# A change to a kernel

A Trainium2 kernel in raw Bass. Each change is traced through the code before it is run; then its result is given, and at the end why.

## The inputs

From the reference program:

~~~python
kernel_name = 'mk_gnn_resnorm_d4_gnn_r32_c984d5'
~~~

The reference program's inputs, by name, type and shape:

~~~text
x: float32 [3125, 32]
src: int32 [100000]
dst: int32 [100000]
edge_type_86: int32 [100000]
L0_gnn_weight: float32 [16, 32, 32]
L0_gnn_w_comp: float32 [86, 16]
L0_gnn_self_loop_weight: float32 [32, 32]
L0_gnn_A1_w: float32 [32, 32]
L0_gnn_A1_b: float32 [32]
L0_gnn_A2_w: float32 [32, 32]
L0_gnn_A2_b: float32 [32]
L0_gnn_rel_emb: float32 [86, 32]
L2_gnn_attn_w: float32 [64]
~~~

## The kernel

This version passes the check below. Parts that the changes do not touch are left out, as marked.

~~~python
from contextlib import ExitStack
from math import sqrt
import concourse.bass as bass
from concourse import mybir
F32, I32 = mybir.dt.float32, mybir.dt.int32
I8, BF16, F16, FP8, U8 = mybir.dt.int8, mybir.dt.bfloat16, mybir.dt.float16, mybir.dt.float8e4, mybir.dt.uint8
ALU, ACT, AX = mybir.AluOpType, mybir.ActivationFunctionType, mybir.AxisListType
P = 128
NODES, FEAT = 3125, 32
BLOCKS = -(-NODES // P)
NODES_PAD = BLOCKS * P
EDGES = 100000
TILES = -(-EDGES // P)
RELS, BASES = 86, 16
ROW = 64
BANK = 512
CHUNKS = [(c, min(BANK, NODES - c)) for c in range(0, NODES, BANK)]
PER_BANK = BANK // ROW
STEPS, ALPHA = 10, 0.1
# ... lines 20 to 24 left out
SLOTS = 4
GROUPS = -(-TILES // SLOTS)
WINDOW = SLOTS * P
GROUPED = GROUPS * WINDOW
PAGE = 20
STARTS = (0, 1, 5, 9)
WIDTH = 11
HOTS = WIDTH + 1
PAIR_DSTS = (8, WIDTH, WIDTH, HOTS)
PAIRS = PAGE * BLOCKS
LINE = 7
LINES = GROUPS // LINE
BATCH = 4
BATCHES = GROUPS // BATCH
AHEAD = 21
SIDES = 14
# ... lines 41 to 49 left out
MIXES = BASES + 1
SCORED = FEAT + 1
REL_COLS = SCORED + BASES
SIDE = RELS + PAGE
PROJ = 2 * FEAT + SCORED
PROJ_AT, PROJ_PER_BANK = 100, 5
assert LINES * LINE == GROUPS == BATCHES * BATCH and PAIRS <= BANK and LINE_ROWS * LINE_GROUPS == GROUPS
ADJ_COLS = BLOCKS * P
ADJ_MAX = 8
PARTS = 2 * FEAT + 1
PART_SCALE = 128.0
SET = 4
SETS = -(-BLOCKS // SET)
SUM_AT = 72
SOFT = FEAT + 1
SOFT_SCALE = 8192.0
SOFT_PER_BANK = 7
# ... lines 67 to 70 left out
DEGREES_BEFORE = (5, 15, 16)
SRC_NORM_MAX, DST_NORM_MAX = 0.945, 100.0
SUM_BANKS = 8 - SET
EARLY = 5 * SET
P_REL, P_SUM, P_MAX, P_SOFT, P_OUTDEG, P_PROP = range(6)
ROWS_GATHERED = {P_REL: 3, P_SUM: 1, P_MAX: 2, P_SOFT: 2, P_OUTDEG: 0, P_PROP: 1}
SUM_COLS = {P_REL: FEAT, P_SUM: FEAT + 1, P_SOFT: FEAT + 1, P_OUTDEG: 1, P_PROP: FEAT}
def rows_of(b):
    return min(P, NODES - b * P)
class Chain:
    def __init__(self, eng, sem):
        self.eng, self.sem, self.count, self.loops = eng, sem, 0, []
    def value(self):
        total = self.count
        for var, per_turn, _, _ in self.loops:
            total = var * per_turn + total
        return total
    def link(self, instruction):
        self.step(instruction)
        self.wait()
# ... lines 91 to 104 left out
    def cut(self, cols, dt=F32, n=P, n0=0):
# ... lines 106 to 111 left out
def gnn(nc, x_pad, edges, src_cols, dst_cols, next_cols, bases, dst_rows_in, rel_rows_in, a1_rows, a2_rows, rel_emb_cols,
         weight, w_comp, w_comp_t, self_loop, a1_t, a2_t, rel_emb, attn_w, out):
    ctx = ExitStack()
    with ctx:
        def sb(name, shape, dt=F32):
            return ctx.enter_context(nc.sbuf_tensor(name, shape, dt))
        def sem(name):
            return ctx.enter_context(nc.semaphore(name))
# ... lines 120 to 129 left out
        work = sb("work", [P, BLOCKS, FEAT])
        stat = sb("stat", [P, 4, BLOCKS])
        src_norm = sb("src_norm", [P, BLOCKS])
# ... lines 133 to 146 left out
        eps = sb("eps", [P, 1])
# ... lines 148 to 156 left out
        adj = adj_words[:, :].bitcast(FP8)[:, 0:BLOCKS * ADJ_COLS].rearrange("p (b n) -> p b n", b=BLOCKS)
# ... lines 158 to 211 left out
        nothing = sweep.cut(BANK, BF16, n=1)
        square_sums = sweep.cut(GROUPS)
        HOT_NO_AT = 7 * BANK + 256
        COUNTS, FETCHED, MIXED, MOVED, SMALL = [bank * BANK for bank in (0, 2, 4, 6, 7)]
        dense = Carver(arena, ARENA)
        parts = dense.cut(2 * BLOCKS * (PARTS + 1), F16).rearrange("p (s b c) -> p s b c", s=2, b=BLOCKS)
        restart = dense.cut(BLOCKS * FEAT).rearrange("p (b f) -> p b f", b=BLOCKS)
        keep, unscale = dense.cut(BLOCKS), dense.cut(BLOCKS)
# ... lines 220 to 223 left out
        by_dst = dense.cut(2 * BLOCKS).rearrange("p (e b) -> p e b", e=2)
        spread_of = dense.cut(4)
        score_row = dense.cut(NODES_PAD)
        scaled = dense.cut(2 * BLOCKS * SOFT).rearrange("p (e b c) -> p e b c", e=2, b=BLOCKS)
        soft_parts = dense.cut(BLOCKS * 4 * SOFT, F16).rearrange("p (b h e c) -> p b h e c", b=BLOCKS, h=2, e=2)
# ... lines 229 to 237 left out
        soft_sums = dense.cut(2 * BLOCKS * SOFT).rearrange("p (e b c) -> p e b c", e=2, b=BLOCKS)
        def soft_at(j):
            return (4 + j // SOFT_PER_BANK) * BANK + j % SOFT_PER_BANK * 2 * SOFT
        def all_at(j):
            return soft_at(j) - 4 * BANK
        ps = ctx.enter_context(nc.psum_tensor("ps", [P, 8 * BANK], F32))
        def ps_block(b, cols, n=P, first_bank=0):
            at = first_bank * BANK + b * ROW
            return ps[0:n, at:at + cols]
        def ps_blocks(cols, b0, b1, n=P):
            return ps[0:n, b0 * ROW:b1 * ROW].rearrange("p (b c) -> p b c", c=ROW)[:, :, 0:cols]
        def proj_at(b):
            return b // PROJ_PER_BANK * BANK + b % PROJ_PER_BANK * PROJ_AT
        def proj_blocks(n, first, last):
            banks = ps[:, n * BANK:n * BANK + PROJ_PER_BANK * PROJ_AT].rearrange("p (b c) -> p b c", c=PROJ_AT)
# ... lines 253 to 258 stand in the diff
        vector_steps = sem("vector_steps")
        src_loaded, edges_loaded = sem("src_loaded"), sem("edges_loaded")
        small_out, small_copied = sem("small_out"), sem("small_copied")
        xT_out, xT_ready = sem("xT_out"), sem("xT_ready")
# ... lines 263 to 283 left out
        flags_counted, flags_summed = sem("flags_counted"), sem("flags_summed")
        dense_steps = sem("dense_steps")
        layer_sums, layer_nodes, layer_copied = sem("layer_sums"), sem("layer_nodes"), sem("layer_copied")
        d_root_in, d_root_out = sem("d_root_in"), sem("d_root_out")
# ... lines 288 to 293 stand in the diff
        soft_parts_ready = sem("soft_parts_ready")
        masks_made, scalar_masks = sem("masks_made"), sem("scalar_masks")
        above_ready, above_used = sem("above_ready"), sem("above_used")
        general_steps = sem("general_steps")
# ... lines 298 to 314 left out
        result_ready, stored = sem("result_ready"), sem("stored")
# ... lines 316 to 320 left out
        nth_sum = {p: n + 1 for n, p in enumerate(summed)}
# ... lines 322 to 333 left out
        def _(sp):
# ... lines 335 to 356 left out
            def run_sweep():
# ... lines 358 to 367 left out
                for g in range(GROUPS):
                    if g % LINE == 0:
# ... lines 370 to 373 left out
                        sp.dma_start(lines[0:RELS, c % 2, :], line_table[0:1, of].to_broadcast([RELS, LINE * WINDOW]))\
                          .then_inc(line_in[c % 2], 16)
                        sp.dma_start(lines[RELS:SIDE, c % 2, :], line_table[1:2, of].to_broadcast([PAGE, LINE * WINDOW]))\
# ... lines 377 to 385 left out
                    store_rows(g)
                sp.wait_ge(rows_paged, 16 * GROUPS)
                sp.dma_start(agg[:, 0:BLOCKS - 1, 0:FEAT], agg_table[0:(BLOCKS - 1) * P, :].rearrange("(b p) f -> p b f", p=P))\
                  .then_inc(agg_loaded, 16)
# ... lines 390 to 398 stand in the diff
                dtable = dst_table.rearrange("(b p) c -> p b c", p=P)
                def load_tiles(base):
                    with sp.Fori(0, TILES) as t:
# ... lines 402 to 412 left out
                with sp.Fori(0, STEPS) as s:
# ... lines 414 to 416 left out
                sp.wait_ge(result_ready, 1)
                sp.dma_start(out.rearrange("(b p) f -> p b f", p=P), x[:]).then_inc(stored, 16)
                sp.wait_ge(stored, 16)
# ... lines 420 to 487 left out
        def _(pe):
            pe.wait_ge(inputs_loaded, 16 * LOADS)
            pe.wait_ge(constants_made, CONSTANTS)
            for b in range(BLOCKS):
                mm = nc.tensor.matmul(ps[0:FEAT, b * P:(b + 1) * P], x[:, b, :], ident[:], start=True, stop=True)
                if b % 4 == 3 or b == BLOCKS - 1:
                    mm.then_inc(xT_out, 1)
# ... lines 495 to 499 left out
            for b in range(BLOCKS):
                if b % 4 == 0:
                    pe.wait_ge(xT_ready, b // 4 + 1)
                mm = nc.tensor.matmul(ps[:, proj_at(b):proj_at(b) + PROJ], xT[:, b * P:(b + 1) * P], a12[:],
                                      start=True, stop=True)
                if b % PROJ_PER_BANK == PROJ_PER_BANK - 1:
                    mm.then_inc(projected, 1)
# ... lines 507 to 509 left out
            def run_sweep():
                pe.wait_ge(sweep_cleared, 1)
                def fetch(g):
# ... lines 513 to 517 left out
                    for k in range(SLOTS):
                        at = FETCHED + g % 2 * BANK + k * REL_COLS
                        e = g % LINE * WINDOW + k * P
                        for j in range(3):
                            mm = nc.tensor.matmul(ps[:, at:at + REL_COLS], lines[:, c % 2, e:e + P], side[:, g % SIDES, j, :],
                                                  start=(j == 0), stop=(j == 2))
                    mm.then_inc(fetched, 1)
                def count(g):
# ... lines 526 to 529 left out
                    for k in range(SLOTS):
                        first, end = STARTS[k], STARTS[k] + min(PAIR_DSTS[k], WIDTH)
                        for d0, d1 in ((first, counted_to), (counted_to, end)):
                            if d1 > d0:
                                mm = nc.tensor.matmul(ps[:, at + d0 * BLOCKS:at + d1 * BLOCKS], row_hot[:, h, k, :],
# ... lines 535 to 537 left out
                    if g + 1 < GROUPS:
# ... lines 539 to 541 left out
                        mm = nc.tensor.matmul(ps[:, to:to + BLOCKS], row_hot[:, h, SLOTS - 1, :],
                                              pair_hot[:, h, SLOTS - 1, WIDTH * BLOCKS:HOTS * BLOCKS], start=True, stop=False)
                    mm.then_inc(pairs_used, 1)
                def sum_mixed(g):
                    pe.wait_ge(mixed_ready, g + 1)
                    at, h, u = MIXED + g % 2 * BANK, g % 2, g % AHEAD
                    for q in range(SLOTS):
                        first = STARTS[q] * MIXES
                        mm = nc.tensor.matmul(ps[q * FEAT:(q + 1) * FEAT, at + first:at + first + WIDTH * MIXES],
                                              xp[:, u, q, 0:FEAT], mixed[:, h, q, 0:WIDTH, :].rearrange("p d m -> p (d m)"),
                                              start=True, stop=True, tile_position=(0, q * FEAT))
                    if g + 1 < GROUPS:
                        if g >= 1:
                            pe.wait_ge(sumsT_copied, g)
                        to, q = MIXED + (g + 1) % 2 * BANK, SLOTS - 1
                        mm = nc.tensor.matmul(ps[q * FEAT:(q + 1) * FEAT, to:to + MIXES], xp[:, u, q, 0:FEAT],
                                              mixed[:, h, q, WIDTH, :], start=True, stop=True, tile_position=(0, q * FEAT))
                    mm.then_inc(mixed_used, 1)
                def times_bases(c):
                    pe.wait_ge(sumsT_copied, (c + 1) * BATCH)
                    pe.wait_ge(moved_copied, c)
                    for m in range(MIXES):
                        mm = nc.tensor.matmul(ps[0:BATCH * PAGE, MOVED:MOVED + FEAT], sumsT[:, c % 2, :, m], mix[:, m, :],
                                              start=(m == 0), stop=(m == MIXES - 1))
                    mm.then_inc(moved_out, 1)
                for bank in range(2):
                    nc.tensor.matmul(ps[:, MIXED + bank * BANK:MIXED + bank * BANK + PAGE * MIXES], nothing[:, 0:P],
# ... lines 569 to 576 left out
                    if g % BATCH == 1 and g > BATCH:
                        times_bases(g // BATCH - 1)
                times_bases(BATCHES - 1)
                pe.wait_ge(flags_counted, 1)
# ... lines 581 to 587 stand in the diff
                            pe.wait_ge(set_read, before + (n - SUM_BANKS + 1))
                        spans = [(0, EARLY), (EARLY, BLOCKS)] if n == 0 else [(0, BLOCKS)]
                        for first, last in spans:
                            for j in blocks:
# ... lines 592 to 598 stand in the diff
                        mm.then_inc(set_summed, 1)
                neighbour_sum(0, 1, PARTS)
                pe.wait_ge(s_dst_ready, 1)
                for b in range(BLOCKS):
                    mm = nc.tensor.matmul(ps[:, b * P:(b + 1) * P], s_dst[:, b:b + 1].to_broadcast([P, P]), ident[:],
                                          start=True, stop=True)
                    if b % 4 == 3 or b == BLOCKS - 1:
                        mm.then_inc(score_row_out, 1)
                def bank_first(j):
                    return j % SOFT_PER_BANK == 0
                def bank_last(j):
# ... lines 610 to 618 stand in the diff
                    all_sums(b)
                pe.wait_ge(score_row_copied, len(CHUNKS))
                pe.wait_ge(soft_parts_ready, 2)
                for b in range(BLOCKS):
                    pe.wait_ge(above_ready, b + 1)
                    for j in range(BLOCKS):
                        for h in range(2):
                            mm = nc.tensor.matmul(ps[:, soft_at(j):soft_at(j) + 2 * SOFT],
                                                  above[:, b % MASKS, j * P:(j + 1) * P],
                                                  soft_parts[:, b, h].rearrange("p e c -> p (e c)"),
                                                  start=(b == 0 and h == 0 and bank_first(j)),
                                                  stop=(b == BLOCKS - 1 and h == 1 and bank_last(j)))
# ... lines 631 to 637 stand in the diff
                    mm = nc.tensor.matmul(ps[0:RELS, c * BANK:(c + 1) * BANK], wc[:], wb[:, c * BANK:(c + 1) * BANK],
                                          start=True, stop=True)
                mm.then_inc(relations_out, 1)
                pe.sem_inc(tile_done, 1)
                def edge_sums(p, tile):
                    cols = SUM_COLS[p]
                    for c, w in CHUNKS:
                        nc.tensor.matmul(ps[0:cols, c:c + w], zeros[:, 0:cols], zeros[:, 0:w], start=True, stop=False)
                    with pe.Fori(0, TILES) as t:
                        pe.wait_ge(tile_ready, t + tile + 1)
                        for c, w in CHUNKS:
                            mm = nc.tensor.matmul(ps[0:cols, c:c + w], val[:, 0:cols], hot[:, c:c + w],
                                                  start=False, stop=False)
                        mm.then_inc(tile_done, 1)
                    for c, w in CHUNKS:
                        mm = nc.tensor.matmul(ps[0:cols, c:c + w], zeros[:, 0:cols], zeros[:, 0:w], start=False, stop=True)
                    mm.then_inc(sums_out, 1)
                def to_nodes(p, nth):
                    pe.wait_ge(sums_copied, nth)
                    cols = SUM_COLS[p]
                    for b in range(BLOCKS):
                        mm = nc.tensor.matmul(ps_block(b, cols, rows_of(b)), aggT[0:cols, b * P:b * P + rows_of(b)],
                                              ident[0:cols, 0:cols], start=True, stop=True)
                    mm.then_inc(nodes_out, 1)
                def top_to_nodes(nth):
                    pe.wait_ge(top_ready, nth)
                    for b in range(BLOCKS):
                        n = rows_of(b)
                        mm = nc.tensor.matmul(ps[0:n, b * P:(b + 1) * P], top_g[:, b * P:b * P + n], ident[:],
                                              start=True, stop=True)
                    mm.then_inc(top_out, 1)
                for p in range(P_PROP):
# ... lines 670 to 673 left out
                    if p == P_REL:
# ... lines 675 to 677 left out
                        for b in range(BLOCKS):
                            mm = nc.tensor.matmul(ps[0:FEAT, b * P:(b + 1) * P], last_row[:, b, 0:FEAT], ident[:],
                                                  start=True, stop=True)
                        mm.then_inc(lastT_out, 1)
                        pe.wait_ge(lastT_ready, 1)
                        for b in range(BLOCKS):
                            mm = nc.tensor.matmul(ps_block(b, FEAT), lastT[:, b * P:(b + 1) * P], sl[:],
                                                  start=True, stop=True)
                        mm.then_inc(current_out, 1)
# ... lines 687 to 694 left out
        def _(act):
# ... lines 696 to 701 left out
            for nth, c in enumerate(range(0, NODES_PAD, BANK)):
                w = min(BANK, NODES_PAD - c)
                act.wait_ge(xT_out, nth + 1)
                a.copy(xT[0:FEAT, c:c + w], ps[0:FEAT, c:c + w]).then_inc(xT_ready, 1)
            for n in range(BLOCKS // PROJ_PER_BANK):
                act.wait_ge(projected, n + 1)
                last = a.copy(q_whole[:, n * PROJ_PER_BANK:(n + 1) * PROJ_PER_BANK, :], proj_blocks(n, 2 * FEAT, PROJ))
            last.then_inc(q_made, 1)
            for n in range(BLOCKS // PROJ_PER_BANK):
                own = slice(n * PROJ_PER_BANK, (n + 1) * PROJ_PER_BANK)
                a.copy(rows[:, own, FEAT:ROW], proj_blocks(n, 0, FEAT))
                last = a.copy(dst_rows[:, own, :], proj_blocks(n, FEAT, 2 * FEAT))
            last.then_inc(rows_made, 1)
            def run_sweep():
                act.wait_ge(sweep_cleared, 1)
                def make_rows(g):
# ... lines 718 to 720 left out
                    for k in range(ROWS_BY_SCALAR):
                        last = a.activation(row_hot[:, h, k, :], row_no[:], ACT.Square, bias=row_f[:, g, k:k + 1], scale=-1.0)
                    last.then_inc(row_distances, 1)
                    act.wait_ge(row_distances, g + 1)
                    hot_rows = row_hot[:, h, 0:ROWS_BY_SCALAR].rearrange("p k v -> p (k v)")
                    a.activation(hot_rows, hot_rows, ACT.Relu, bias=1.0, scale=-1.0).then_inc(row_hot_ready, 1)
# ... lines 727 to 775 left out
            def run_dense():
                def root(nth):
                    act.wait_ge(d_root_in, nth)
                    a.activation(stat[:, 2, :], stat[:, 1, :], ACT.Sqrt, bias=eps[:], scale=1.0 / FEAT)\
                     .then_inc(d_root_out, 1)
# ... lines 781 to 785 left out
                first, second, third = DEGREES_BEFORE
                a.activation(spare[:], eps[:], ACT.Sqrt)
                out_degrees(0, first)
                root(1)
                out_degrees(first, second)
                root(2)
                out_degrees(second, third)
                def copy_score_row(first, last):
                    for c in range(first, last):
# ... lines 795 to 797 left out
                def high_parts(nth, e):
                    act.wait_ge(scaled_ready, nth)
                    a.copy(soft_parts[:, :, 0, e, :], scaled[:, e]).then_inc(high_ready, 1)
                a.activation(spare[:], eps[:], ACT.Exp)
                act.wait_ge(arguments_ready, 1)
                a.activation(by_src[:, 1, :], level, ACT.Exp, scale=SLOPE)
                a.activation(by_src[:, 0, :], level, ACT.Exp).then_inc(factors_ready, 1)
# ... lines 805 to 809 left out
                a.activation(by_dst.rearrange("p e b -> p (e b)"), by_dst.rearrange("p e b -> p (e b)"), ACT.Exp)\
                 .then_inc(factors_ready, 1)
                act.wait_ge(score_row_copied, len(CHUNKS))
                done = third
                for n, b in enumerate(BY_SCALAR):
                    if n >= 2:
                        act.wait_ge(above_ready, BY_SCALAR[n - 2] + 1)
                    a.activation(mask_signs[:, 2 + n % 2, 0:NODES], score_row[:, 0:NODES], ACT.Sign, bias=least[:, b:b + 1],
                                 scale=-1.0).then_inc(scalar_masks, 1)
                    if n >= 1:
                        out_degrees(done, done + 1)
                        done += 1
                out_degrees(done, BLOCKS)
# ... lines 823 to 830 stand in the diff
                    nc.scalar.activation(score_g[:, 1:2], score_g[:, 0:1], ACT.Tanh, scale=1.0 / sqrt(FEAT))\
                       .then_inc(weight_out, 1)
                for n in (1, 2):
                    act.wait_ge(root_in, n)
                    nc.scalar.activation(stat[:, 2, :], stat[:, 1, :], ACT.Sqrt, bias=eps[:], scale=1.0 / FEAT)\
# ... lines 836 to 840 left out
                nc.scalar.activation(stat[:, 2, :], stat[:, 1, :], ACT.Sqrt, bias=eps[:], scale=1.0 / FEAT)\
                   .then_inc(root_out, 1)
                act.wait_ge(root_in, 4)
                nc.scalar.activation(src_norm[:], src_norm[:], ACT.Sqrt).then_inc(root_out, 1)
                nc.scalar.activation(dst_norm[:], dst_norm[:], ACT.Sqrt).then_inc(root_out, 1)
                act.wait_ge(root_in, 5)
                nc.scalar.activation(stat[:, 2, :], stat[:, 1, :], ACT.Sqrt, bias=eps[:], scale=1.0 / FEAT)\
# ... lines 848 to 850 left out
        def _(dve):
# ... lines 852 to 854 left out
            def spread(per_node, cols):
                return per_node.unsqueeze(2).to_broadcast([P, BLOCKS, cols])
            def norm_start(link):
                link(v.tensor_reduce(stat[:, 0, :], x[:], AX.X, ALU.add))
                link(v.tensor_scalar(stat[:, 0, :], stat[:, 0, :], -1.0 / FEAT, None, ALU.mult))
                link(v.tensor_tensor(x[:], x[:], spread(stat[:, 0, :], FEAT), ALU.add))
                link(v.tensor_tensor(work[:], x[:], x[:], ALU.mult))
                link(v.tensor_reduce(stat[:, 1, :], work[:], AX.X, ALU.add))
            def norm_end(link):
                link(v.reciprocal(stat[:, 3, :], stat[:, 2, :]))
                link(v.tensor_tensor(x[:], x[:], spread(stat[:, 3, :], FEAT), ALU.mult))
            def split(link, whole, rest, to):
                link(v.tensor_copy(to[0], whole))
                link(v.tensor_tensor(rest, whole, to[0], ALU.subtract))
# ... lines 869 to 946 left out
            def run_sweep():
# ... lines 948 to 956 left out
                def make_line(g):
# ... lines 958 to 960 left out
                    own = lines[:, c % 2, g % LINE * WINDOW:(g % LINE + 1) * WINDOW]
                    v.tensor_scalar(own, own, side_no[0:SIDE, 1:2], None, ALU.is_equal).then_inc(lines_ready, 1)
# ... lines 963 to 968 left out
                def make_pairs(g):
# ... lines 970 to 972 left out
                    for k in range(SLOTS):
# ... lines 974 to 976 left out
                        last = v.tensor_scalar(pair_hot[:, h, k, 0:n], pair_no[:, 0:n], pair_of[:, g, k:k + 1], None,
                                               ALU.is_equal)
                    last.then_inc(pairs_ready, 1)
# ... lines 980 to 982 left out
                def score_edges(g):
# ... lines 984 to 988 left out
                    v.tensor_reduce(score[:, g % 2, :], product, AX.X, ALU.add).then_inc(score_ready, 1)
                def make_mixed(g):
# ... lines 991 to 994 left out
                    v.tensor_tensor(mixed[:, g % 2, :, :, BASES], next_no_ps.unsqueeze(1).to_broadcast(n),
                                    last_off_1[:, g, :].unsqueeze(2).to_broadcast(n), ALU.is_equal)
                    dve.wait_ge(weight_ready, g + 1)
                    link(v.scalar_tensor_tensor(out=weighted, in0=weight_e[:, g % 2, :].unsqueeze(2)
                                                .to_broadcast([P, SLOTS, HOTS]), scalar=0.0, in1=own_hot,
                                                op0=ALU.max, op1=ALU.mult))
                    n = [P, SLOTS, HOTS, BASES]
                    v.tensor_tensor(mixed[:, g % 2, :, :, 0:BASES],
                                    fetched_of(g)[:, :, SCORED:REL_COLS].unsqueeze(2).to_broadcast(n),
                                    weighted.unsqueeze(3).to_broadcast(n), ALU.mult).then_inc(mixed_ready, 1)
# ... lines 1005 to 1018 left out
                link(v.tensor_reduce(flag_parts[:, 1:2], square_sums, AX.X, ALU.max))
# ... lines 1020 to 1024 left out
            def run_dense():
                chain = Chain(dve, dense_steps)
                link = chain.link
                def layer_norm(nth):
                    norm_start(link)
# ... lines 1030 to 1037 stand in the diff
                    blocks = ps[:, sum_at(n, 0):sum_at(n, 0) + SET * to_next].rearrange("p (k c) -> p k c", c=to_next)
# ... lines 1039 to 1044 stand in the diff
                link(v.memset(all_but_lowest, ALL_BUT_LOWEST))
                link(v.memset(above_words[:, :, -(-NODES // 4):NODE_WORDS], 0))
                link(v.tensor_scalar(work[:], agg[:, :, 0:FEAT], 0.0, None, ALU.max))
                link(v.tensor_tensor(x[:], x[:], work[:], ALU.add))
                layer_norm(1)
                for n in range(SETS):
                    b0, b1 = set_blocks(n)
                    link(v.tensor_scalar(parts[:, 1, b0:b1, HIGH], x[:, b0:b1, :], PART_SCALE, None, ALU.mult))
                    link(v.scalar_tensor_tensor(out=parts[:, 1, b0:b1, LOW], in0=x[:, b0:b1, :], scalar=PART_SCALE,
                                                in1=parts[:, 1, b0:b1, HIGH], op0=ALU.mult, op1=ALU.subtract))
                    dve.sem_inc(parts_ready, 1)
                for n in range(SETS):
                    b0, b1 = set_blocks(n)
                    dve.wait_ge(set_summed, n + 1)
                    link(v.tensor_reduce(work[:, b0:b1, :], both_parts(n), AX.X, ALU.add))
                    link(v.tensor_scalar(dst_norm[:, b0:b1].unsqueeze(2), summed(n, COUNT), 1.0, None, ALU.max))
                    dve.sem_inc(set_read, 1)
                    link(v.scalar_tensor_tensor(out=x[:, b0:b1, :], in0=work[:, b0:b1, :], scalar=1.0 / PART_SCALE,
                                                in1=x[:, b0:b1, :], op0=ALU.mult, op1=ALU.add))
                layer_norm(2)
                def own_scores(half, to):
                    w = attn[:, half * FEAT:(half + 1) * FEAT].unsqueeze(1).to_broadcast([P, BLOCKS, FEAT])
                    link(v.tensor_tensor(work[:], x[:], w, ALU.mult))
                    link(v.tensor_reduce(to, work[:], AX.X, ALU.add))
# ... lines 1069 to 1071 left out
                link(v.tensor_reduce(spread_of[:, 0:1], s_src, AX.X, ALU.max))
# ... lines 1073 to 1075 left out
                link(v.tensor_scalar(level, s_src, spread_of[:, 1:2], None, ALU.subtract))
                link(v.tensor_scalar(by_dst[:, 0, :], s_dst, spread_of[:, 1:2], None, ALU.add))
                link(v.scalar_tensor_tensor(out=top, in0=by_dst[:, 0, :], scalar=SLOPE, in1=by_dst[:, 0, :],
                                            op0=ALU.mult, op1=ALU.max))
                link(v.scalar_tensor_tensor(out=by_dst[:, 1, :], in0=by_dst[:, 0, :], scalar=SLOPE, in1=top,
                                            op0=ALU.mult, op1=ALU.subtract))
                link(v.tensor_tensor(by_dst[:, 0, :], by_dst[:, 0, :], top, ALU.subtract))
                dve.sem_inc(arguments_ready, 1)
                dve.wait_ge(factors_ready, 1)
# ... lines 1085 to 1089 left out
                for nth, e in ((1, 1), (2, 0)):
                    dve.wait_ge(high_ready, nth)
                    link(v.tensor_tensor(soft_parts[:, :, 1, e, :], scaled[:, e], soft_parts[:, :, 0, e, :], ALU.subtract))
# ... lines 1093 to 1122 left out
                link(v.tensor_scalar(src_norm[:], src_count, 1.0, None, ALU.max))
                dve.sem_inc(d_root_in, 1)
                dve.wait_ge(d_root_out, 3)
                link(v.tensor_scalar(unscale, src_norm[:], 1.0 / PART_SCALE, None, ALU.mult))
                link(v.reciprocal(stat[:, 0, :], src_norm[:]))
                link(v.tensor_scalar(src_norm[:], stat[:, 0, :], PART_SCALE, None, ALU.mult))
# ... lines 1129 to 1153 stand in the diff
                    link(v.tensor_copy(parts[:, half, b0:b1, HIGH], work[:, b0:b1, :]))
# ... lines 1155 to 1179 stand in the diff
                def layer_norm(_, roots):
                    norm_start(link)
                    dve.sem_inc(root_in, 1)
                    dve.wait_ge(root_out, roots)
                    norm_end(link)
                def sums_to_nodes(p, nth):
                    cols = SUM_COLS[p]
                    dve.wait_ge(sums_out, nth)
                    for c, w in CHUNKS:
                        link(v.tensor_copy(aggT[0:cols, c:c + w], ps[0:cols, c:c + w]))
                    dve.sem_inc(sums_copied, 1)
                    dve.wait_ge(nodes_out, nth)
                    for b in range(0, BLOCKS, PER_BANK):
                        e = min(b + PER_BANK, BLOCKS - 1)
                        if e > b:
                            link(v.tensor_copy(agg[:, b:e, 0:cols], ps_blocks(cols, b, e)))
                    n = rows_of(BLOCKS - 1)
                    link(v.tensor_copy(agg[0:n, BLOCKS - 1:BLOCKS, 0:cols], ps_blocks(cols, BLOCKS - 1, BLOCKS, n)))
                def top_to_nodes(nth):
                    dve.sem_inc(top_ready, 1)
                    dve.wait_ge(top_out, nth)
                    for b in range(BLOCKS):
                        n = rows_of(b)
                        link(v.tensor_reduce(stat[0:n, 3, b:b + 1], ps[0:n, b * P:(b + 1) * P], AX.X, ALU.max))
# ... lines 1204 to 1210 left out
                link(v.memset(stat[:], 0.0))
# ... lines 1212 to 1215 left out
                for c in range(0, FEAT * FEAT, BANK):
# ... lines 1217 to 1354 left out
                dve.sem_inc(result_ready, 1)
# ... lines 1356 to 1376 left out
    after = np.full((GROUPED,), NOWHERE, np.int32)
# ... lines 1378 to 1406 left out
~~~

## The check

Each version is built for the chip and then run in the instruction-level simulator with its race detector on. The run must end, and the outputs must be finite and agree with the reference within bounds. A version can fail by a data race, a semaphore race, a deadlock, NaN or inf, wrong values, a read of memory that it has not written, or a refusal by the build. The simulator fills memory that was never written with NaN and refuses most reads of bytes that still belong to an earlier tile.

## Change 1, to the kernel above

~~~diff
--- before.py
+++ after.py
@@ -253,6 +253,12 @@
             return banks[:, :, first:last]
         def sum_at(n, k):
             return k * BANK if n == 0 else (SET + (n - 1) % SUM_BANKS) * BANK + k * SUM_AT
+        def first_at(j):
+            return j // SET * BANK + j % SET * ROW
+        def set_blocks(n):
+            return n * SET, min((n + 1) * SET, BLOCKS)
+        soft_chunks = [(b, min(b + SOFT_PER_BANK, BLOCKS)) for b in range(0, BLOCKS, SOFT_PER_BANK)]
+        normed = soft_chunks + [set_blocks(n) for n in range(SETS)]
         inputs_loaded = sem("inputs_loaded")
         constants_made = sem("constants_made")
         cleared = sem("cleared")
@@ -288,6 +294,7 @@
         parts_ready, set_summed, set_read = sem("parts_ready"), sem("set_summed"), sem("set_read")
         degree_out = sem("degree_out")
         range_in, range_out = sem("range_in"), sem("range_out")
+        all_summed, tail_root_in, tail_root_out = sem("all_summed"), sem("tail_root_in"), sem("tail_root_out")
         s_dst_ready, score_row_out, score_row_copied = sem("s_dst_ready"), sem("score_row_out"), sem("score_row_copied")
         arguments_ready, factors_ready = sem("arguments_ready"), sem("factors_ready")
         scaled_ready, high_ready = sem("scaled_ready"), sem("high_ready")
@@ -390,9 +397,11 @@
                 last = rows_of(BLOCKS - 1)
                 sp.dma_start(agg[0:last, BLOCKS - 1, 0:FEAT], agg_table[(BLOCKS - 1) * P:NODES, :]).then_inc(agg_loaded, 16)
             def run_dense():
-                sp.wait_ge(result_ready, 1)
-                sp.dma_start(out.rearrange("(b p) f -> p b f", p=P), x[:]).then_inc(stored, 16)
-                sp.wait_ge(stored, 16)
+                by_block = out.rearrange("(b p) f -> p b f", p=P)
+                for nth, (b0, b1) in enumerate(((0, EARLY), (EARLY, BLOCKS))):
+                    sp.wait_ge(result_ready, nth + 1)
+                    sp.dma_start(by_block[:, b0:b1, :], x[:, b0:b1, :]).then_inc(stored, 16)
+                sp.wait_ge(stored, 32)
             def run_general():
                 sp.dma_start(rel_rows[:, 0:FEAT], rel_emb).then_inc(embedding_in, 16)
                 table = feat_table.rearrange("(b p) c -> p b c", p=P)
@@ -581,7 +590,29 @@
                 nc.tensor.matmul(ps[:, SMALL:SMALL + 1], ones[:], flag_parts[:, 0:1], start=True, stop=True)\
                   .then_inc(flags_summed, 1)
             def run_dense():
+                def first_propagation():
+                    last_block = BLOCKS - 1
+                    def first_products(j, first, last):
+                        for b in range(first, last):
+                            mm = nc.tensor.matmul(ps[:, first_at(j):first_at(j) + 2 * FEAT], adj[:, b, j * P:(j + 1) * P],
+                                                  parts[:, 0, b, 0:2 * FEAT], start=(b == 0 and j % SET == 0),
+                                                  stop=(b == last_block and (j % SET == SET - 1 or j == last_block)))
+                        return mm
+                    first, second = soft_chunks[0][1], soft_chunks[1][1]
+                    pe.wait_ge(parts_ready, SETS + 1)
+                    for j in range(last_block):
+                        first_products(j, 0, first)
+                    pe.wait_ge(parts_ready, SETS + 2)
+                    for j in range(last_block):
+                        first_products(j, first, second)
+                    first_products(last_block, 0, second)
+                    pe.wait_ge(parts_ready, SETS + len(soft_chunks))
+                    for n in range(SETS):
+                        for j in range(*set_blocks(n)):
+                            mm = first_products(j, second, BLOCKS)
+                        mm.then_inc(set_summed, 1)
                 def neighbour_sum(before, half, cols):
+                    parts_before = before if before == 0 else before - SETS + len(soft_chunks)
                     for n in range(SETS):
                         blocks = range(n * SET, min((n + 1) * SET, BLOCKS))
                         if n > SUM_BANKS:
@@ -592,7 +623,7 @@
                                 at = sum_at(n, j % SET)
                                 for b in range(first, last):
                                     if n == 0 and j == 0 and b % SET == 0:
-                                        pe.wait_ge(parts_ready, before + (b // SET + 1))
+                                        pe.wait_ge(parts_ready, parts_before + (b // SET + 1))
                                     mm = nc.tensor.matmul(ps[:, at:at + cols], adj[:, b, j * P:(j + 1) * P],
                                                           parts[:, half, b, 0:cols],
                                                           start=(b == 0), stop=(b == BLOCKS - 1))
@@ -610,9 +641,11 @@
                     return j % SOFT_PER_BANK == SOFT_PER_BANK - 1 or j == BLOCKS - 1
                 def all_sums(b):
                     for j in range(BLOCKS):
-                        nc.tensor.matmul(ps[:, all_at(j):all_at(j) + 2 * SOFT], adj[:, b, j * P:(j + 1) * P],
-                                         soft_parts[:, b, :, 1, :], start=(b == 0 and bank_first(j)),
-                                         stop=(b == BLOCKS - 1 and bank_last(j)))
+                        mm = nc.tensor.matmul(ps[:, all_at(j):all_at(j) + 2 * SOFT], adj[:, b, j * P:(j + 1) * P],
+                                              soft_parts[:, b, :, 1, :], start=(b == 0 and bank_first(j)),
+                                              stop=(b == BLOCKS - 1 and bank_last(j)))
+                    if b == BLOCKS - 1:
+                        mm.then_inc(all_summed, 1)
                 pe.wait_ge(score_row_copied, 4)
                 pe.wait_ge(soft_parts_ready, 1)
                 for b in range(ALL_LEAD):
@@ -631,7 +664,8 @@
                     mm.then_inc(above_used, 1)
                     if b + ALL_LEAD < BLOCKS:
                         all_sums(b + ALL_LEAD)
-                for s in range(STEPS):
+                first_propagation()
+                for s in range(1, STEPS):
                     neighbour_sum((s + 1) * SETS, s % 2, 2 * FEAT)
             def run_general():
                 for c in range(FEAT * FEAT // BANK):
@@ -823,8 +857,10 @@
                 act.wait_ge(d_root_in, 3)
                 a.activation(src_norm[:], src_norm[:], ACT.Sqrt)
                 a.activation(dst_norm[:], dst_norm[:], ACT.Sqrt).then_inc(d_root_out, 1)
-                root(4)
-                root(5)
+                for n, (b0, b1) in enumerate(normed):
+                    act.wait_ge(tail_root_in, n + 1)
+                    a.activation(stat[:, 2, b0:b1], stat[:, 1, b0:b1], ACT.Sqrt, bias=eps[:], scale=1.0 / FEAT)\
+                     .then_inc(tail_root_out, 1)
             def run_general():
                 with act.Fori(0, TILES) as t:
                     act.wait_ge(score_out, t + 1)
@@ -1030,8 +1066,22 @@
                     dve.sem_inc(d_root_in, 1)
                     dve.wait_ge(d_root_out, nth)
                     norm_end(link)
-                def set_blocks(n):
-                    return n * SET, min((n + 1) * SET, BLOCKS)
+                def over(per_node, b0, b1, cols=FEAT):
+                    return per_node[:, b0:b1].unsqueeze(2).to_broadcast([P, b1 - b0, cols])
+                def center(n):
+                    b0, b1 = normed[n]
+                    own = x[:, b0:b1, :]
+                    link(v.tensor_reduce(stat[:, 0, b0:b1], own, AX.X, ALU.add))
+                    link(v.scalar_tensor_tensor(out=own, in0=over(stat[:, 0, :], b0, b1), scalar=-1.0 / FEAT, in1=own,
+                                                op0=ALU.mult, op1=ALU.add))
+                    link(v.tensor_tensor(work[:, b0:b1, :], own, own, ALU.mult))
+                    link(v.tensor_reduce(stat[:, 1, b0:b1], work[:, b0:b1, :], AX.X, ALU.add))
+                    dve.sem_inc(tail_root_in, 1)
+                def scale_rows(n):
+                    b0, b1 = normed[n]
+                    dve.wait_ge(tail_root_out, n + 1)
+                    link(v.reciprocal(stat[:, 3, b0:b1], stat[:, 2, b0:b1]))
+                    link(v.tensor_tensor(x[:, b0:b1, :], x[:, b0:b1, :], over(stat[:, 3, :], b0, b1), ALU.mult))
                 def summed(n, cols):
                     b0, b1 = set_blocks(n)
                     to_next = BANK if n == 0 else SUM_AT
@@ -1039,6 +1089,9 @@
                     return blocks[:, 0:b1 - b0, cols]
                 def both_parts(n):
                     return summed(n, slice(0, 2 * FEAT)).rearrange("p k (h f) -> p k f h", h=2)
+                def first_parts(n):
+                    b0, b1 = set_blocks(n)
+                    return ps[:, first_at(b0):first_at(b0) + (b1 - b0) * ROW].rearrange("p (k h f) -> p k f h", h=2, f=FEAT)
                 HIGH, LOW, COUNT = slice(0, FEAT), slice(FEAT, 2 * FEAT), slice(2 * FEAT, PARTS)
                 dve.wait_ge(agg_loaded, 32)
                 link(v.memset(parts[:, 1, :, COUNT], 1.0))
@@ -1129,25 +1182,39 @@
                 link(v.reciprocal(keep, dst_norm[:]))
                 link(v.scalar_tensor_tensor(out=keep, in0=keep, scalar=1.0 - ALPHA, in1=stat[:, 0, :],
                                             op0=ALU.mult, op1=ALU.mult))
+                positive, total = soft_sums[:, 0], soft_sums[:, 1]
+                dve.wait_ge(all_summed, 1)
+                for b0, b1 in soft_chunks:
+                    every = ps[:, all_at(b0):all_at(b0) + (b1 - b0) * 2 * SOFT].rearrange("p (b h c) -> p b c h", h=2, c=SOFT)
+                    link(v.tensor_reduce(total[:, b0:b1, :], every, AX.X, ALU.add))
+                dve.wait_ge(factors_ready, 2)
                 dve.wait_ge(above_used, BLOCKS)
-                dve.wait_ge(factors_ready, 2)
-                positive, total = soft_sums[:, 0], soft_sums[:, 1]
-                for b0 in range(0, BLOCKS, SOFT_PER_BANK):
-                    b1 = min(b0 + SOFT_PER_BANK, BLOCKS)
+                def soft_start(c):
+                    b0, b1 = soft_chunks[c]
                     sums = ps[:, soft_at(b0):soft_at(b0) + (b1 - b0) * 2 * SOFT].rearrange("p (b e c) -> p b e c", e=2, c=SOFT)
-                    every = ps[:, all_at(b0):all_at(b0) + (b1 - b0) * 2 * SOFT].rearrange("p (b h c) -> p b c h", h=2, c=SOFT)
-                    v.tensor_tensor(positive[:, b0:b1, :], sums[:, :, 0, :],
-                                    by_dst[:, 0, b0:b1].unsqueeze(2).to_broadcast([P, b1 - b0, SOFT]), ALU.mult)
-                    link(v.tensor_reduce(total[:, b0:b1, :], every, AX.X, ALU.add))
-                    link(v.tensor_tensor(total[:, b0:b1, :], total[:, b0:b1, :], sums[:, :, 1, :], ALU.subtract))
-                link(v.tensor_tensor(total, total, by_dst[:, 1, :].unsqueeze(2).to_broadcast([P, BLOCKS, SOFT]), ALU.mult))
-                link(v.tensor_tensor(total, total, positive, ALU.add))
-                link(v.tensor_scalar(stat[:, 0, :], total[:, :, FEAT], 1e-30, None, ALU.max))
-                link(v.reciprocal(stat[:, 1, :], stat[:, 0, :]))
-                link(v.tensor_tensor(work[:], total[:, :, 0:FEAT], spread(stat[:, 1, :], FEAT), ALU.mult))
-                link(v.tensor_tensor(x[:], x[:], work[:], ALU.add))
-                layer_norm(4)
-                link(v.tensor_tensor(work[:], x[:], spread(src_norm[:], FEAT), ALU.mult))
+                    own, new = total[:, b0:b1, :], work[:, b0:b1, :]
+                    v.tensor_tensor(positive[:, b0:b1, :], sums[:, :, 0, :], over(by_dst[:, 0, :], b0, b1, SOFT), ALU.mult)
+                    link(v.tensor_tensor(own, own, sums[:, :, 1, :], ALU.subtract))
+                    link(v.tensor_tensor(own, own, over(by_dst[:, 1, :], b0, b1, SOFT), ALU.mult))
+                    link(v.tensor_tensor(own, own, positive[:, b0:b1, :], ALU.add))
+                    link(v.tensor_scalar(stat[:, 0, b0:b1], own[:, :, FEAT], 1e-30, None, ALU.max))
+                    link(v.reciprocal(stat[:, 2, b0:b1], stat[:, 0, b0:b1]))
+                    link(v.tensor_tensor(new, own[:, :, 0:FEAT], over(stat[:, 2, :], b0, b1), ALU.mult))
+                    link(v.tensor_tensor(x[:, b0:b1, :], x[:, b0:b1, :], new, ALU.add))
+                    center(c)
+                def soft_end(c):
+                    b0, b1 = soft_chunks[c]
+                    scale_rows(c)
+                    new = work[:, b0:b1, :]
+                    link(v.tensor_tensor(new, x[:, b0:b1, :], over(src_norm[:], b0, b1), ALU.mult))
+                    link(v.tensor_copy(parts[:, 0, b0:b1, HIGH], new))
+                    link(v.tensor_tensor(parts[:, 0, b0:b1, LOW], new, parts[:, 0, b0:b1, HIGH], ALU.subtract))
+                    dve.sem_inc(parts_ready, 1)
+                for c in range(len(soft_chunks)):
+                    soft_start(c)
+                    if c >= 1:
+                        soft_end(c - 1)
+                soft_end(len(soft_chunks) - 1)
                 link(v.tensor_scalar(restart, work[:], ALPHA, None, ALU.mult))
                 def split_set(n, half):
                     b0, b1 = set_blocks(n)
@@ -1155,25 +1222,32 @@
                     link(v.tensor_tensor(parts[:, half, b0:b1, LOW], work[:, b0:b1, :], parts[:, half, b0:b1, HIGH],
                                          ALU.subtract))
                     dve.sem_inc(parts_ready, 1)
-                for n in range(SETS):
-                    split_set(n, 0)
-                def propagate(before, half):
+                def end_set(n):
+                    nth = len(soft_chunks) + n
+                    scale_rows(nth)
+                    if normed[nth][1] in (EARLY, BLOCKS):
+                        dve.sem_inc(result_ready, 1)
+                def propagate(s):
                     for n in range(SETS):
                         b0, b1 = set_blocks(n)
                         new = work[:, b0:b1, :]
-                        dve.wait_ge(set_summed, before + (n + 1))
-                        link(v.tensor_reduce(new, both_parts(n), AX.X, ALU.add))
+                        dve.wait_ge(set_summed, (s + 1) * SETS + n + 1)
+                        link(v.tensor_reduce(new, first_parts(n) if s == 0 else both_parts(n), AX.X, ALU.add))
                         dve.sem_inc(set_read, 1)
-                        link(v.tensor_tensor(new, new, keep[:, b0:b1].unsqueeze(2).to_broadcast([P, b1 - b0, FEAT]),
-                                             ALU.mult))
+                        link(v.tensor_tensor(new, new, over(keep, b0, b1), ALU.mult))
                         link(v.tensor_tensor(new, new, restart[:, b0:b1, :], ALU.add))
-                        split_set(n, 1 - half)
+                        if s + 1 < STEPS:
+                            split_set(n, 1 - s % 2)
+                        else:
+                            link(v.tensor_tensor(new, new, over(unscale, b0, b1), ALU.mult))
+                            link(v.tensor_tensor(x[:, b0:b1, :], x[:, b0:b1, :], new, ALU.add))
+                            center(len(soft_chunks) + n)
+                            if n >= 1:
+                                end_set(n - 1)
+                    if s + 1 == STEPS:
+                        end_set(SETS - 1)
                 for s in range(STEPS):
-                    propagate((s + 1) * SETS, s % 2)
-                link(v.tensor_tensor(work[:], work[:], spread(unscale, FEAT), ALU.mult))
-                link(v.tensor_tensor(x[:], x[:], work[:], ALU.add))
-                layer_norm(5)
-                dve.sem_inc(result_ready, 1)
+                    propagate(s)
             def run_general():
                 chain = Chain(dve, general_steps)
                 link = chain.link
~~~

### Trace

1. Hunks, in order.
- Helpers: `first_at(j) = j//4*512 + j%4*64`; `set_blocks` moved up; `soft_chunks` = (0,7),(7,14),(14,21),(21,25); `normed` has 4+7 = 11 entries. BLOCKS=25, SETS=7, SUM_BANKS=4, EARLY=20.
- New semaphores `all_summed`, `tail_root_in`, `tail_root_out`.
- SP: two stores, blocks 0:20 and 20:25, on `result_ready` 1 and 2; final wait `stored` 32.
- PE: `first_propagation` writes banks 0 to 6, reads `parts[:, 0]`, waits `parts_ready`, increments `set_summed`; `parts_before` added.
- PE: the `parts_ready` wait uses `parts_before`.
- PE: the last `all_sums` increments `all_summed`.
- PE: `first_propagation()` replaces step 0.
- ACT: 11 chunked Sqrt instructions replace `root(4)`, `root(5)`.
- DVE: `over`, `center`, `scale_rows`.
- DVE: `first_parts`.
- DVE: softmax tail per chunk, writing `parts[:, 0]`, 4 increments instead of 7.
- DVE: `propagate(s)` with the last norm per set, `result_ready` twice.

2. `parts_ready` counts. The layer-2 loop gives 1 to 7. `soft_end(0..3)` gives 8 to 11. PE waits 8, 9 and 11, then reads b in 0:7, 0:14 and 14:25, matching chunks 0, 1 and 2 to 3. Step s=1 has before=14, `parts_before` = 14−7+4 = 11, waits 12 to 18, which are the `split_set` increments of `propagate(0)` into half 1, read as `s % 2` = 1. For s=9: before=70, `parts_before`=67, waits 68 to 74; DVE total is 11+9·7 = 74. The count is reachable and exact.

3. `set_summed` and `set_read`. The first `neighbour_sum` gives 1 to 7, `first_propagation` 8 to 14. `propagate(0)` waits `7+n+1` = 8 to 14. For s=9 it waits 71 to 77; PE gives 14+63 = 77. `set_read` still rises once per set, so `before + (n - SUM_BANKS + 1)` keeps its meaning: s=1, n=5 waits 16, set 1 of `propagate(1)`.

4. First pass against DVE reads of PSUM. `all_at` uses banks 0 to 3, `soft_at` banks 4 to 7, bank 4+c for chunk c. After wait 8, PE writes j=0..23, banks 0 to 5. Can DVE still be reading these? The `every` reductions of banks 0 to 3 are linked and come before every `soft_start`. The DVE order is start0, start1, end0 (8), start2, end1 (9), start3, end2, end3. So banks 4 and 5 were read in start0 and start1 before increment 8. The unlinked `positive` product is followed on the same FIFO queue by linked instructions, one of which reads `positive`. PE stays out of banks 6 and 7 while start2 and start3 read them.

5. Bank 6. j=24 gives `first_at` = 3072, bank 6, first written by `first_products(last_block, 0, second)` after wait 9. Start2, the reader of bank 6, precedes end1, which makes 9. Bank 7 is never written by this pass. That deferral closes the conflict.

6. Written-bits. `start=(b == 0 and j % SET == 0)` fires once per bank, on the first matmul there. The Trainium skill, page "PSUM — Partial Sum Buffer", states that a start clears the bits of the whole bank over the written quadrants, and that later groups in disjoint columns overwrite where the bit is clear. For j=0: start at b=0 clears bank 0, then b=1..6 add. For j=1: columns 64:128 are clear, b=0 overwrites, the rest add. No second start falls in the bank. j=24, b=0 clears bank 6. All 128 partitions are written, and each output is 64 columns within a bank. `stop` comes on the last matmul of each bank (j%4==3 or j=24, b=24).

7. Third pass against `propagate(0)`. Set n lies wholly in bank n; `set_summed` sits on its last matmul, and matmuls complete in program order (the Trainium skill, page "TensorE: Matmul & The Clock Gate"). DVE reads bank n while PE writes n+1. `first_parts` views 4·64 columns as (k h f), HIGH then LOW, as `parts[..., 0:2*FEAT]` lays them out; n=6 views 64 columns at 3072.

8. Step s=1 against those reads. Set 0 writes banks 0 to 3 (`k * BANK`), while `first_parts(1..3)` live in banks 1 to 3: is one overwritten early? j=0, span (0,20), waits 12 to 16 at b=0,4,…,16 while writing bank 0 only, read before 12. j=1 (bank 1) issues after wait 16, which follows the reads of sets 0 to 4. Banks 1 to 3 are therefore read. The span (20,25) waits 17 and 18, so sets 1 to 4 (banks 4 to 7) start after all seven reads. During set 0, DVE reads banks 4 to 6, which PE leaves alone.

9. `all_summed`. The increment is on j=24 of b=24, the last `all_sums` matmul, which runs once either in the lead loop or at b+ALL_LEAD=24. DVE reads banks 0 to 3 while PE may still accumulate in banks 4 to 7: different banks. DVE now blocks here before the `above_used` wait. The production of `above_ready` (lines 1093 to 1122 and others) is left out; the old code waited `above_used` ≥ 25 at the same place, a later PE event than or close to this one, and nothing of DVE's after this point fed it. `total` is written no earlier than DVE's own preceding linked work; its carve is a separate `dense.cut`.

10. `stat` between DVE and ACT. ACT reads `stat[:, 1, b0:b1]` after `tail_root_in` n+1 and writes `stat[:, 2, b0:b1]`. `soft_start(c)` uses `stat[:, 2, b0:b1]` as scratch, written and read, both linked, before `center(c)` increments. While ACT works on chunk c, DVE touches columns of chunk c+1 or, in `scale_rows`, row 3. At the final sets, the columns were last touched by ACT in chunks whose `tail_root_out` DVE awaited (1 to 4). `keep` consumed `stat[:, 0, :]` through a link first. Counts: 11 in, 11 out; `end_set(n)` waits 5+n. ACT reaches the loop after `d_root_in` 3, already given. Consecutive activations touch disjoint columns.

11. Values. `center` computes sum·(−1/32)+x, the same as `norm_start`. `soft_end` leaves `work` = x·src_norm per chunk, and `soft_start(c+1)` touches other columns, so `restart` sees all 25 blocks. The last step applies `unscale`, adds to x and normalises per set, as before. The dropped final split had no reader. Each new instruction has at most one PSUM input; `scalar_tensor_tensor` with a broadcast `in0` already appears in `make_mixed`, here with three dims, both inputs from partition 0.

12. Stores. `normed[nth][1]` is 20 for set 4 and 25 for set 6, so `result_ready` rises twice, after linked scales. The first DMA reads x blocks 0:20 while DVE writes only 20:25. `stored` is waited only at the full 32, so sharing it between two DMAs is unambiguous. `parts[:, 0]` is rewritten by `propagate(1)` set n after `set_summed` 15, which follows all of `first_propagation`.

13. Weighing. Counts, banks, bits and values all close. The riskiest new access is `first_propagation` writing banks 4 to 6 while DVE works through `soft_at`; it is closed by `soft_start(1)` preceding increment 8 and by deferring `last_block` to `parts_ready` ≥ `SETS + 2`. The forecast is a pass.

Verdict before the run: it passes the check (chance of passing: 85 in 100).

### Result

The version passed the check.

## Why change 1 passed

A near version failed with a data race:

~~~text
PsumBankConflict: PSUM bank conflict (core 0): DVE READ(ps) and the earlier PE WRITE(ps) both use PSUM bank 0, partitions 0-31, and nothing orders them: the earlier instruction is PE instruction #8916 and engine DVE is only synchronized with PE instructions through #8901.
Prior Instruction I-19897 :  PE Matmult out=[dt.float32@ps_set+320:[[4096, 128], [1, 64]]] in=[dt.float16@arena_set+1122:[[43300, 128], [1, 64]], dt.float8e4@adj_words_set+55040:[[80000, 128], [1, 128]]] start_tensor_calc=False stop_tensor_calc=False tile_size=(128, 128) tile_position=(0, 0) 
[cut]
~~~

From that version to this one:

~~~diff
--- before.py
+++ after.py
@@ -255,7 +255,5 @@
             return k * BANK if n == 0 else (SET + (n - 1) % SUM_BANKS) * BANK + k * SUM_AT
         def first_at(j):
-            n = j // SET
-            half = 1 if n == SETS - 1 else n % 2
-            return n // 2 * BANK + half * (BANK // 2) + j % SET * ROW
+            return j // SET * BANK + j % SET * ROW
         def set_blocks(n):
             return n * SET, min((n + 1) * SET, BLOCKS)
@@ -594,19 +592,23 @@
             def run_dense():
                 def first_propagation():
-                    for nth, (first, last) in enumerate(soft_chunks[0:2]):
-                        pe.wait_ge(parts_ready, SETS + nth + 1)
-                        for j in range(BLOCKS):
-                            for b in range(first, last):
-                                nc.tensor.matmul(ps[:, first_at(j):first_at(j) + 2 * FEAT], adj[:, b, j * P:(j + 1) * P],
-                                                 parts[:, 0, b, 0:2 * FEAT], start=(b == 0 and j % (2 * SET) == 0),
-                                                 stop=False)
+                    last_block = BLOCKS - 1
+                    def first_products(j, first, last):
+                        for b in range(first, last):
+                            mm = nc.tensor.matmul(ps[:, first_at(j):first_at(j) + 2 * FEAT], adj[:, b, j * P:(j + 1) * P],
+                                                  parts[:, 0, b, 0:2 * FEAT], start=(b == 0 and j % SET == 0),
+                                                  stop=(b == last_block and (j % SET == SET - 1 or j == last_block)))
+                        return mm
+                    first, second = soft_chunks[0][1], soft_chunks[1][1]
+                    pe.wait_ge(parts_ready, SETS + 1)
+                    for j in range(last_block):
+                        first_products(j, 0, first)
+                    pe.wait_ge(parts_ready, SETS + 2)
+                    for j in range(last_block):
+                        first_products(j, first, second)
+                    first_products(last_block, 0, second)
                     pe.wait_ge(parts_ready, SETS + len(soft_chunks))
                     for n in range(SETS):
                         for j in range(*set_blocks(n)):
-                            for b in range(soft_chunks[2][0], BLOCKS):
-                                mm = nc.tensor.matmul(ps[:, first_at(j):first_at(j) + 2 * FEAT],
-                                                      adj[:, b, j * P:(j + 1) * P], parts[:, 0, b, 0:2 * FEAT],
-                                                      start=False,
-                                                      stop=(b == BLOCKS - 1 and (j % (2 * SET) == 2 * SET - 1 or j == b)))
+                            mm = first_products(j, second, BLOCKS)
                         mm.then_inc(set_summed, 1)
                 def neighbour_sum(before, half, cols):
~~~

The weakest place is the third pass of `first_propagation`, where PE still accumulates set n+1 while `propagate(0)` reads set n after `set_summed`. `return j // SET * BANK + j % SET * ROW` gives each set its own bank, so the two engines never share one.

The near version packed two sets per bank: set 0 in columns 0 to 255 of bank 0, set 1 in 256 to 511. The message's matmul writes `ps_set+320`, which is 256 + 64, so j=5 of set 1, with `start_tensor_calc=False`. The DVE read is likely `first_parts(0)`; the message does not name it. The gap fits: #8901 to #8916 is 15 instructions, inside j=5's range of 12 to 22 after set 0's last matmul (11 matmuls per j).

The rule is in the Trainium skill, page "PSUM — Partial Sum Buffer": two engines on one bank and quadrant collide even on disjoint columns, and readers get wrong data. The message agrees.

Seven banks reach into `soft_at` banks 4 to 6. `range(last_block)` in the first two passes, with `first_products(last_block, 0, second)` after `SETS + 2`, keeps bank 6 free until `soft_start(2)` has read it; omitting that deferral is not run. The chip is not run either.

The trace in hindsight. The forecast was right. Step 7 decided it: "Set n lies wholly in bank n", so DVE reads bank n while PE writes bank n+1. Steps 4 and 5 closed the overlap with `soft_at`. Step 13 ranked that overlap as riskiest, whereas the near version broke at step 7's access.

No numbered conclusion is false, but step 10 is incomplete: while ACT works on chunk c, `scale_rows(c - 1)` also reads `stat[:, 2, b0:b1]` of chunk c−1, whose columns ACT has already finished and `tail_root_out` covers.

Step 9 rested on left-out lines: `ALL_LEAD` and the producer of `above_ready`. Step 12 assumed the unprinted shape of `out` covers 25 blocks. The pass settles these for the simulator only: no deadlock at `all_summed`, and the stores agree with the reference.

To carry over. When a change lets DVE read finished PSUM sums while PE keeps accumulating the next set, compute the bank of each set from the offset function and check that the set being read shares no bank with any set still being written; disjoint columns in one bank and quadrant do not separate them.
